# Feed-forward stage: gated product kept in PSUM, with the bank layout and its semaphore waits reassigned

A Trainium2 kernel in raw Bass, reviewed for correctness before it was run.

## The reference

~~~python
import numpy as np
import jax
import jax.numpy as jnp
def _softmax(x, axis=-1):
    return jax.nn.softmax(x, axis=axis)
def _gelu(x):
    return jax.nn.gelu(x, approximate=True)
def _silu(x):
    return jax.nn.silu(x)
def _sigmoid(x):
    return jax.nn.sigmoid(x)
def _layernorm(x, axis=-1, eps=1e-05):
    m = jnp.mean(x, axis=axis, keepdims=True)
    v = jnp.var(x, axis=axis, keepdims=True)
    return (x - m) / jnp.sqrt(v + eps)
def _scatter_add(tgt, idx, src, axis=0):
    return tgt.at[idx].add(src)
def _segment_sum(src, seg, n):
    return jax.ops.segment_sum(src, seg, n)
kernel_name = 'mk_flamingo_gated_d2_seqx_r8_5703f4'
def setup_inputs(seed: int=0):
    np.random.seed(seed)
    _w = jnp.asarray
    def _rec_inputs():
        import jax
        import jax.numpy as jnp
        _rk = jax.random.key(seed)
        x = -0.0005146 + 1 * jax.random.normal(jax.random.fold_in(_rk, 1), (2, 512, 128), jnp.float32)
        _lenS = 512 - jax.random.randint(jax.random.fold_in(_rk, 7), (2,), 0, max(1, 512 // 4) + 1, jnp.int32)
        _lenS2 = 154 - jax.random.randint(jax.random.fold_in(_rk, 8), (2,), 0, max(1, 154 // 4) + 1, jnp.int32)
        _ctx_768P = jax.random.normal(jax.random.fold_in(_rk, 11), (2, 16, 96), jnp.float32)
        _ctx_768c = jax.random.dirichlet(jax.random.fold_in(_rk, 511), 0.3 * jnp.ones((16,), jnp.float32), (2, 154))
        _ctx_768t = jnp.einsum('bsk,bkd->bsd', _ctx_768c, _ctx_768P)
        _ctx_768t = _ctx_768t * jax.lax.rsqrt(jnp.mean(jnp.square(_ctx_768t)) + 1e-12) * 0.953939
        ctx_768 = -0.00040386 + 0.999972 * (_ctx_768t + 0.3 * jax.random.normal(jax.random.fold_in(_rk, 611), (2, 154, 96), jnp.float32))
        _validS = jnp.arange(512)[None, :] < _lenS[:, None]
        _validS2 = jnp.arange(154)[None, :] < _lenS2[:, None]
        _causal = jnp.tril(jnp.ones((512, 512), dtype=bool))
        mask_BxS2_bk0 = jnp.logical_not(jnp.broadcast_to(_validS2[:, :], (2, 154)))
        _g = jax.random.normal(jax.random.fold_in(_rk, 9001), (2, 2), jnp.float32)
        _g = jnp.sign(_g) * jnp.maximum(jnp.abs(_g), 1.0) + (_g == 0) * 1.0
        g_xattn = _g[0]
        g_ffn = _g[1]
        return (x, ctx_768, mask_BxS2_bk0, g_xattn, g_ffn)
    x, ctx_768, mask_BxS2_bk0, g_xattn, g_ffn = _rec_inputs()
    def _L0_xattn_setup():
        import jax, jax.numpy as jnp
        import numpy as np
        DIM_IN, DIM_LAT, DIM_HEAD = (96, 128, 64)
        INNER = max(DIM_LAT, DIM_IN)
        HEADS = INNER // DIM_HEAD
        SCALE = DIM_HEAD ** (-0.5)
        RMS_EPS = 1e-08
        LN_EPS = 1e-05
        def layernorm(x, g, b):
            mu = jnp.mean(x, axis=-1, keepdims=True)
            var = jnp.mean((x - mu) ** 2, axis=-1, keepdims=True)
            return (x - mu) * jax.lax.rsqrt(var + LN_EPS) * g + b
        def rmsnorm(x, gamma):
            norm = jnp.sqrt(jnp.sum(x * x, axis=-1, keepdims=True)) * x.shape[-1] ** (-0.5)
            return x / jnp.maximum(norm, RMS_EPS) * gamma
        key = jax.random.key(seed)
        ks = jax.random.split(key, 12)
        b, n, m = (4, 512, 64)
        x = jax.random.normal(ks[0], (b, n, DIM_IN), jnp.float32)
        latents = jax.random.normal(ks[1], (b, m, DIM_LAT), jnp.float32)
        mask = jax.random.randint(ks[2], (b, n), 0, 2).astype(bool)
        s = lambda k, sh, fan: jax.random.normal(k, sh, jnp.float32) * fan ** (-0.5)
        return {'x': x, 'latents': latents, 'mask': mask, 'ln_x_g': jnp.ones((DIM_IN,), jnp.float32), 'ln_x_b': jnp.zeros((DIM_IN,), jnp.float32), 'ln_l_g': jnp.ones((DIM_LAT,), jnp.float32), 'ln_l_b': jnp.zeros((DIM_LAT,), jnp.float32), 'qn_g': jnp.ones((DIM_HEAD,), jnp.float32), 'kn_g': jnp.ones((DIM_HEAD,), jnp.float32), 'Wq': s(ks[3], (INNER, DIM_LAT), DIM_LAT), 'Wkv': s(ks[4], (2 * INNER, DIM_IN), DIM_IN), 'Wlkv': s(ks[5], (2 * INNER, DIM_LAT), DIM_LAT), 'Wo': s(ks[6], (DIM_LAT, INNER), INNER), 'bo': jnp.zeros((DIM_LAT,), jnp.float32)}
    _L0_xattn_all = _L0_xattn_setup()
    _L0_xattn_in = {k: v for k, v in _L0_xattn_all.items() if k in ('ln_x_g', 'ln_x_b', 'ln_l_g', 'ln_l_b', 'qn_g', 'kn_g', 'Wq', 'Wkv', 'Wlkv', 'Wo', 'bo')}
    del _L0_xattn_all
    def _L0_ffn_setup():
        import jax, jax.numpy as jnp
        import numpy as np
        D_MODEL = 128
        HIDDEN = 512
        NUM_EXPERTS = 8
        TOP_K = 2
        DEPTH = 12
        DEPTH_SCALE = 1.0 / np.sqrt(DEPTH)
        key = jax.random.key(seed)
        k_x, k_r, k_g, k_u, k_d = jax.random.split(key, 5)
        s_in = 1.0 / np.sqrt(D_MODEL)
        s_hid = 1.0 / np.sqrt(HIDDEN)
        return {'x': jax.random.normal(k_x, (2, 256, D_MODEL), dtype=jnp.float32), 'Wr': jax.random.normal(k_r, (D_MODEL, NUM_EXPERTS), dtype=jnp.float32) * s_in, 'Wg': jax.random.normal(k_g, (NUM_EXPERTS, D_MODEL, HIDDEN), dtype=jnp.float32) * s_in, 'Wu': jax.random.normal(k_u, (NUM_EXPERTS, D_MODEL, HIDDEN), dtype=jnp.float32) * s_in, 'Wd': jax.random.normal(k_d, (NUM_EXPERTS, HIDDEN, D_MODEL), dtype=jnp.float32) * s_hid}
    _L0_ffn_all = _L0_ffn_setup()
    _L0_ffn_in = {k: v for k, v in _L0_ffn_all.items() if k in ('Wr', 'Wg', 'Wu', 'Wd')}
    del _L0_ffn_all
    def _L1_xattn_setup():
        import jax, jax.numpy as jnp
        import numpy as np
        N_HEADS = 16
        DIM_EMBED = 128
        DIM_CROSS = 96
        DIM_HEAD = DIM_EMBED // N_HEADS
        key = jax.random.key(seed)
        ks = jax.random.split(key, 10)
        B, Sq, Sk = (8, 512, 77)
        s_e = 1.0 / np.sqrt(DIM_EMBED)
        s_c = 1.0 / np.sqrt(DIM_CROSS)
        return {'x': jax.random.normal(ks[0], (B, Sq, DIM_EMBED), jnp.float32), 'y': jax.random.normal(ks[1], (B, Sk, DIM_CROSS), jnp.float32), 'wq': jax.random.normal(ks[2], (DIM_EMBED, DIM_EMBED), jnp.float32) * s_e, 'bq': jax.random.normal(ks[3], (DIM_EMBED,), jnp.float32) * 0.01, 'wk': jax.random.normal(ks[4], (DIM_CROSS, DIM_EMBED), jnp.float32) * s_c, 'bk': jax.random.normal(ks[5], (DIM_EMBED,), jnp.float32) * 0.01, 'wv': jax.random.normal(ks[6], (DIM_CROSS, DIM_EMBED), jnp.float32) * s_c, 'bv': jax.random.normal(ks[7], (DIM_EMBED,), jnp.float32) * 0.01, 'wo': jax.random.normal(ks[8], (DIM_EMBED, DIM_EMBED), jnp.float32) * s_e, 'bo': jax.random.normal(ks[9], (DIM_EMBED,), jnp.float32) * 0.01}
    _L1_xattn_all = _L1_xattn_setup()
    _L1_xattn_in = {k: v for k, v in _L1_xattn_all.items() if k in ('wq', 'bq', 'wk', 'bk', 'wv', 'bv', 'wo', 'bo')}
    del _L1_xattn_all
    def _L1_ffn_setup():
        import jax, jax.numpy as jnp
        import numpy as np
        D = 128
        E = 12
        HS = 2 * D
        HR = 3 * D
        TAU = 1.5
        def _geglu(h):
            a, g = jnp.split(h, 2, axis=-1)
            return a * jax.nn.gelu(g, approximate=False)
        key = jax.random.key(seed)
        ks = jax.random.split(key, 12)
        def xavier(k, shape):
            fan_in, fan_out = (shape[-2], shape[-1])
            lim = jnp.sqrt(6.0 / (fan_in + fan_out))
            return jax.random.uniform(k, shape, jnp.float32, -lim, lim)
        x = jax.random.normal(ks[0], (2, 128, D), jnp.float32)
        Ws1 = xavier(ks[1], (D, 2 * HS))
        bs1 = jnp.zeros((2 * HS,), jnp.float32)
        Ws2 = xavier(ks[2], (HS, D))
        bs2 = jnp.zeros((D,), jnp.float32)
        We1 = xavier(ks[3], (E, D, 2 * HR))
        be1 = jnp.zeros((E, 2 * HR), jnp.float32)
        We2 = xavier(ks[4], (E, HR, D))
        be2 = jnp.zeros((E, D), jnp.float32)
        Wr = xavier(ks[5], (D, E))
        br = jnp.zeros((E,), jnp.float32)
        return {'x': x, 'Ws1': Ws1, 'bs1': bs1, 'Ws2': Ws2, 'bs2': bs2, 'We1': We1, 'be1': be1, 'We2': We2, 'be2': be2, 'Wr': Wr, 'br': br}
    _L1_ffn_all = _L1_ffn_setup()
    _L1_ffn_in = {k: v for k, v in _L1_ffn_all.items() if k in ('Ws1', 'bs1', 'Ws2', 'bs2', 'We1', 'be1', 'We2', 'be2', 'Wr', 'br')}
    del _L1_ffn_all
    return {'x': x, 'ctx_768': ctx_768, 'mask_BxS2_bk0': mask_BxS2_bk0, 'g_xattn': g_xattn, 'g_ffn': g_ffn, 'L0_xattn_ln_x_g': _L0_xattn_in['ln_x_g'], 'L0_xattn_ln_x_b': _L0_xattn_in['ln_x_b'], 'L0_xattn_ln_l_g': _L0_xattn_in['ln_l_g'], 'L0_xattn_ln_l_b': _L0_xattn_in['ln_l_b'], 'L0_xattn_qn_g': _L0_xattn_in['qn_g'], 'L0_xattn_kn_g': _L0_xattn_in['kn_g'], 'L0_xattn_Wq': _L0_xattn_in['Wq'], 'L0_xattn_Wkv': _L0_xattn_in['Wkv'], 'L0_xattn_Wlkv': _L0_xattn_in['Wlkv'], 'L0_xattn_Wo': _L0_xattn_in['Wo'], 'L0_xattn_bo': _L0_xattn_in['bo'], 'L0_ffn_Wr': _L0_ffn_in['Wr'], 'L0_ffn_Wg': _L0_ffn_in['Wg'], 'L0_ffn_Wu': _L0_ffn_in['Wu'], 'L0_ffn_Wd': _L0_ffn_in['Wd'], 'L1_xattn_wq': _L1_xattn_in['wq'], 'L1_xattn_bq': _L1_xattn_in['bq'], 'L1_xattn_wk': _L1_xattn_in['wk'], 'L1_xattn_bk': _L1_xattn_in['bk'], 'L1_xattn_wv': _L1_xattn_in['wv'], 'L1_xattn_bv': _L1_xattn_in['bv'], 'L1_xattn_wo': _L1_xattn_in['wo'], 'L1_xattn_bo': _L1_xattn_in['bo'], 'L1_ffn_Ws1': _L1_ffn_in['Ws1'], 'L1_ffn_bs1': _L1_ffn_in['bs1'], 'L1_ffn_Ws2': _L1_ffn_in['Ws2'], 'L1_ffn_bs2': _L1_ffn_in['bs2'], 'L1_ffn_We1': _L1_ffn_in['We1'], 'L1_ffn_be1': _L1_ffn_in['be1'], 'L1_ffn_We2': _L1_ffn_in['We2'], 'L1_ffn_be2': _L1_ffn_in['be2'], 'L1_ffn_Wr': _L1_ffn_in['Wr'], 'L1_ffn_br': _L1_ffn_in['br']}
def reference(x, ctx_768, mask_BxS2_bk0, g_xattn, g_ffn, L0_xattn_ln_x_g, L0_xattn_ln_x_b, L0_xattn_ln_l_g, L0_xattn_ln_l_b, L0_xattn_qn_g, L0_xattn_kn_g, L0_xattn_Wq, L0_xattn_Wkv, L0_xattn_Wlkv, L0_xattn_Wo, L0_xattn_bo, L0_ffn_Wr, L0_ffn_Wg, L0_ffn_Wu, L0_ffn_Wd, L1_xattn_wq, L1_xattn_bq, L1_xattn_wk, L1_xattn_bk, L1_xattn_wv, L1_xattn_bv, L1_xattn_wo, L1_xattn_bo, L1_ffn_Ws1, L1_ffn_bs1, L1_ffn_Ws2, L1_ffn_bs2, L1_ffn_We1, L1_ffn_be1, L1_ffn_We2, L1_ffn_be2, L1_ffn_Wr, L1_ffn_br):
    import jax
    import jax.numpy as jnp
    def _L0_xattn_ref(x, latents, mask, ln_x_g, ln_x_b, ln_l_g, ln_l_b, qn_g, kn_g, Wq, Wkv, Wlkv, Wo, bo):
        import jax, jax.numpy as jnp
        import numpy as np
        DIM_IN, DIM_LAT, DIM_HEAD = (96, 128, 64)
        INNER = max(DIM_LAT, DIM_IN)
        HEADS = INNER // DIM_HEAD
        SCALE = DIM_HEAD ** (-0.5)
        RMS_EPS = 1e-08
        LN_EPS = 1e-05
        def layernorm(x, g, b):
            mu = jnp.mean(x, axis=-1, keepdims=True)
            var = jnp.mean((x - mu) ** 2, axis=-1, keepdims=True)
            return (x - mu) * jax.lax.rsqrt(var + LN_EPS) * g + b
        def rmsnorm(x, gamma):
            norm = jnp.sqrt(jnp.sum(x * x, axis=-1, keepdims=True)) * x.shape[-1] ** (-0.5)
            return x / jnp.maximum(norm, RMS_EPS) * gamma
        b, n, _ = x.shape
        m = latents.shape[1]
        xn = layernorm(x, ln_x_g, ln_x_b)
        ln = layernorm(latents, ln_l_g, ln_l_b)
        q = ln @ Wq.T
        kv = jnp.concatenate([xn @ Wkv.T, ln @ Wlkv.T], axis=1)
        k, v = (kv[..., :INNER], kv[..., INNER:])
        split_heads = lambda t: t.reshape(t.shape[0], t.shape[1], HEADS, DIM_HEAD).transpose(0, 2, 1, 3)
        q, k, v = (split_heads(q), split_heads(k), split_heads(v))
        qn = rmsnorm(q, qn_g) * SCALE
        kn = rmsnorm(k, kn_g)
        attn = jnp.einsum('bhid,bhjd->bhij', qn, kn)
        full_mask = jnp.pad(mask, ((0, 0), (0, m)), constant_values=True)
        attn = jnp.where(full_mask[:, None, None, :], attn, -jnp.finfo(attn.dtype).max)
        attn = jax.nn.softmax(attn, axis=-1)
        out = jnp.einsum('bhij,bhjd->bhid', attn, v)
        out = out.transpose(0, 2, 1, 3).reshape(b, m, INNER)
        return out @ Wo.T + bo
    def _L0_ffn_ref(x, Wr, Wg, Wu, Wd):
        import jax, jax.numpy as jnp
        import numpy as np
        D_MODEL = 128
        HIDDEN = 512
        NUM_EXPERTS = 8
        TOP_K = 2
        DEPTH = 12
        DEPTH_SCALE = 1.0 / np.sqrt(DEPTH)
        B, T, C = x.shape
        flat_x = x.reshape(-1, C)
        logits = flat_x @ Wr
        top_vals, top_idx = jax.lax.top_k(logits, TOP_K)
        rw = jax.nn.softmax(top_vals.astype(jnp.float32), axis=-1).astype(x.dtype)
        combine = jnp.sum(rw[..., None] * jax.nn.one_hot(top_idx, NUM_EXPERTS, dtype=x.dtype), axis=1)
        g = jnp.einsum('nc,ech->neh', flat_x, Wg)
        u = jnp.einsum('nc,ech->neh', flat_x, Wu)
        h = jax.nn.silu(g) * u
        eo = jnp.einsum('neh,ehc->nec', h, Wd) * DEPTH_SCALE
        out = jnp.einsum('ne,nec->nc', combine, eo)
        return out.reshape(B, T, C)
    def _L1_xattn_ref(x, y, wq, bq, wk, bk, wv, bv, wo, bo):
        import jax, jax.numpy as jnp
        import numpy as np
        N_HEADS = 16
        DIM_EMBED = 128
        DIM_CROSS = 96
        DIM_HEAD = DIM_EMBED // N_HEADS
        B, Sq, E = x.shape
        H, D = (N_HEADS, DIM_HEAD)
        q = (x @ wq + bq).reshape(B, Sq, H, D).transpose(0, 2, 1, 3)
        k = (y @ wk + bk).reshape(B, -1, H, D).transpose(0, 2, 1, 3)
        v = (y @ wv + bv).reshape(B, -1, H, D).transpose(0, 2, 1, 3)
        scores = jnp.einsum('bhqd,bhkd->bhqk', q, k) / jnp.sqrt(jnp.asarray(D, x.dtype))
        attn = jax.nn.softmax(scores, axis=-1)
        out = jnp.einsum('bhqk,bhkd->bhqd', attn, v)
        out = out.transpose(0, 2, 1, 3).reshape(B, Sq, E)
        return out @ wo + bo
    def _L1_ffn_ref(x, Ws1, bs1, Ws2, bs2, We1, be1, We2, be2, Wr, br):
        import jax, jax.numpy as jnp
        import numpy as np
        D = 128
        E = 12
        HS = 2 * D
        HR = 3 * D
        TAU = 1.5
        def _geglu(h):
            a, g = jnp.split(h, 2, axis=-1)
            return a * jax.nn.gelu(g, approximate=False)
        B, T, Dm = x.shape
        xf = x.reshape(-1, Dm)
        ys = _geglu(xf @ Ws1 + bs1) @ Ws2 + bs2
        logits = (xf @ Wr + br) / TAU
        top_val, top_idx = jax.lax.top_k(logits, 2)
        top_w = jax.nn.softmax(top_val, axis=-1)
        onehot = jax.nn.one_hot(top_idx, E, dtype=x.dtype)
        w = jnp.einsum('nke,nk->ne', onehot, top_w)
        h = jnp.einsum('nd,edh->enh', xf, We1) + be1[:, None, :]
        act = _geglu(h)
        yE = jnp.einsum('enh,ehd->end', act, We2) + be2[:, None, :]
        yr = jnp.einsum('end,ne->nd', yE, w)
        return (ys + yr).reshape(B, T, Dm)
    x = x + jnp.tanh(g_xattn[0]) * _L0_xattn_ref(ctx_768, _layernorm(x, axis=-1), mask_BxS2_bk0, L0_xattn_ln_x_g, L0_xattn_ln_x_b, L0_xattn_ln_l_g, L0_xattn_ln_l_b, L0_xattn_qn_g, L0_xattn_kn_g, L0_xattn_Wq, L0_xattn_Wkv, L0_xattn_Wlkv, L0_xattn_Wo, L0_xattn_bo)
    x = x + jnp.tanh(g_ffn[0]) * _L0_ffn_ref(_layernorm(x, axis=-1), L0_ffn_Wr, L0_ffn_Wg, L0_ffn_Wu, L0_ffn_Wd)
    x = x + jnp.tanh(g_xattn[1]) * _L1_xattn_ref(_layernorm(x, axis=-1), ctx_768, L1_xattn_wq, L1_xattn_bq, L1_xattn_wk, L1_xattn_bk, L1_xattn_wv, L1_xattn_bv, L1_xattn_wo, L1_xattn_bo)
    x = x + jnp.tanh(g_ffn[1]) * _L1_ffn_ref(_layernorm(x, axis=-1), L1_ffn_Ws1, L1_ffn_bs1, L1_ffn_Ws2, L1_ffn_bs2, L1_ffn_We1, L1_ffn_be1, L1_ffn_We2, L1_ffn_be2, L1_ffn_Wr, L1_ffn_br)
    return x
_drawn_inputs = setup_inputs
def setup_inputs(seed=0):
    import zlib
    import numpy as np
    out = dict(_drawn_inputs(seed))
    spreads = {'g_ffn': (-1.0, 0.6),
     'L0_xattn_ln_x_g': (1.0, 0.6),
     'L0_xattn_ln_x_b': (0.0, 0.711),
     'L0_xattn_ln_l_g': (1.0, 0.2),
     'L0_xattn_ln_l_b': (0.0, 0.1),
     'L0_xattn_qn_g': (1.0, 0.6),
     'L0_xattn_kn_g': (1.0, 0.6),
     'L0_xattn_bo': (0.0, 0.1),
     'L1_ffn_bs1': (0.0, 0.1),
     'L1_ffn_bs2': (0.0, 0.1),
     'L1_ffn_be1': (0.0, 0.28),
     'L1_ffn_be2': (0.0, 0.1),
     'L1_ffn_br': (0.0, 0.1)}
    factors = {'L1_xattn_bq': 8.0, 'L1_xattn_bk': 8.0, 'L1_xattn_bv': 4.445, 'L1_xattn_bo': 4.293}
    for name, (base, spread) in spreads.items():
        noise = np.random.default_rng([zlib.crc32(name.encode()), seed]).standard_normal(out[name].shape)
        drawn = base * np.exp(spread * noise) if base else spread * noise
        out[name] = jnp.asarray(drawn.astype(out[name].dtype))
    for name, factor in factors.items():
        out[name] = (out[name] * factor).astype(out[name].dtype)
    return out
~~~

## The kernel before

This version passed the check below.

Parts that the change does not touch are left out, as marked.

~~~python
from contextlib import ExitStack
import concourse.bass as bass
from concourse import mybir
from concourse.alu_op_type import AluOpType as ALU
ACT = mybir.ActivationFunctionType
AX = mybir.AxisListType
F32 = mybir.dt.float32
F32R = mybir.dt.float32r
U8 = mybir.dt.uint8
I32 = mybir.dt.int32
P = 128
B, S, D = 2, 512, 128
T = B * S // P
TB = S // P
N = B * S
CK, DC = 154, 96
KR = CK - P
H0, HD0 = 2, 64
H1, HD1 = 16, 8
G1 = 4
E0, E1 = 8, 12
LN_EPS = 1e-5
RMS_EPS2 = 1e-16
TAU = 1.5
DEPTH_SCALE = 1.0 / 12 ** 0.5
BIG = 1e30
LO = 16
BANKS = 8
COLS = 512
# ... lines 30 to 43 left out
def flamingo(nc, A, out):
    with ExitStack() as ctx:
        def sb(name, shape, dt=F32):
            return ctx.enter_context(nc.sbuf_tensor(name, shape, dt))
        def sem(name):
            return ctx.enter_context(nc.semaphore(name))
# ... lines 50 to 93 left out
        mcol8 = sb("mcol8", [P, 4], U8)
        mcol = sb("mcol", [P, 4])
        pad1 = sb("pad1", [P, 1])
        qkv = sb("qkv", [P, T, 3 * P])
        ckv = sb("ckv", [P, 4, 2 * P])
        ss = sb("ss", [P, T, 4])
        rn = sb("rn", [P, T, 4])
        css = sb("css", [P, 4, 2])
        crn = sb("crn", [P, 4, 2])
        stage = sb("stage", [P, 6144])
        q_s = sb("q_s", [P, 4096], F32R)
        k_a = sb("k_a", [P, 5120], F32R)
        k_b = sb("k_b", [P, 1024], F32R)
        v_a = sb("v_a", [P, 4352])
        v_b = sb("v_b", [P, 1280])
        probs = sb("probs", [P, 4, COLS])
        mx = sb("mx", [P, T, 32])
        mtmp = sb("mtmp", [P, 2, 160])
        small = sb("small", [P, 16, T * 12])
        comb_st = sb("comb_st", [P, T, P])
        combT = sb("combT", [P, N], F32R)
        comb_w = sb("comb_w", [P, T, 13])
        biases = sb("biases", [P, 2, 6])
        selp = sb("selp", [P, 2, P], F32R)
        selpk = sb("selpk", [P, P], F32R)
        raw = sb("raw", [P, 2, 1536])
        wh = sb("wh", [P, 2, 1536], F32R)
        wl = sb("wl", [P, 2, 1536], F32R)
        zh, zl = q_s[:, 0:N], q_s[:, N:2 * N]
        hh = q_s[:, 2 * N:3 * N].rearrange("p (a n) -> p a n", a=2)
        hl = q_s[:, 3 * N:4 * N].rearrange("p (a n) -> p a n", a=2)
        act_out, hid = (qkv[:, :, :].rearrange("p t c -> p (t c)")[:, i * N:(i + 1) * N]
                        .rearrange("p (a n) -> p a n", a=2) for i in range(2))
        yT = qkv[:, :, :].rearrange("p t c -> p (t c)")[:, 2 * N:3 * N]
        oT = zT
        cbs = probs[:, 0:2, :]
        ytmp = probs[:, 2:4, :]
        rcp = act_out
        ps = ctx.enter_context(nc.psum_tensor("ps", [P, BANKS, COLS], F32))
        dve_link, act_link, pool_link = sem("dve_link"), sem("act_link"), sem("pool_link")
        x_in, ctx_in, w0_in, vec_in, w1_in = (sem(n) for n in ("x_in", "ctx_in", "w0_in", "vec_in", "w1_in"))
        const_ready, zeroed = sem("const_ready"), sem("zeroed")
        var_ready, rstd_ready, z_ready, zT_psum, zT_ready = (
            sem(n) for n in ("var_ready", "rstd_ready", "z_ready", "zT_psum", "zT_ready"))
        gate_ready = sem("gate_ready")
        wT_psum, wT_ready, cT_psum, cT_ready, cz_ready = (
            sem(n) for n in ("wT_psum", "wT_ready", "cT_psum", "cT_ready", "cz_ready"))
        proj_psum, proj_used, cproj_psum, cproj_used = (
            sem(n) for n in ("proj_psum", "proj_used", "cproj_psum", "cproj_used"))
        ss_ready, rn_ready = sem("ss_ready"), sem("rn_ready")
        staged, turn_psum, turned_a, turned_v = (sem(n) for n in ("staged", "turn_psum", "turned_a", "turned_v"))
        kv_ready = sem("kv_ready")
        mx_psum, mx_used, zh_ready, zl_ready = (sem(n) for n in ("mx_psum", "mx_used", "zh_ready", "zl_ready"))
        q1_psum, kv1_psum, k1_staged, k1_psum, k1_ready, q1_staged, q1_turned = (
            sem(n) for n in ("q1_psum", "kv1_psum", "k1_staged", "k1_psum", "k1_ready", "q1_staged", "q1_turned"))
        q1_turn_psum, q1_full_psum, q1_full, mx1_psum, mx1_used, shift1_staged = (
            sem(n) for n in ("q1_turn_psum", "q1_full_psum", "q1_full", "mx1_psum", "mx1_used", "shift1_staged"))
        beT_psum, beT_ready, yinit_psum, y_init = (sem(n) for n in ("beT_psum", "beT_ready", "yinit_psum", "y_init"))
        shift_staged, shift_psum, shift_ready = sem("shift_staged"), sem("shift_psum"), sem("shift_ready")
        scores_ready, probs_ready, pv_done = sem("scores_ready"), sem("probs_ready"), sem("pv_done")
        oT_ready, o_psum, res_ready = sem("oT_ready"), sem("o_psum"), sem("res_ready")
        route_psum, gap_ready, e_ready, comb_staged, comb_psum, comb_ready = (
            sem(n) for n in ("route_psum", "gap_ready", "e_ready", "comb_staged", "comb_psum", "comb_ready"))
        y_turned, y_added, out_done = sem("y_turned"), sem("y_added"), sem("out_done")
        ffn_sem = [{n: sem(f"{n}_{i}") for n in (
            "w_in_a", "w_in_b", "w_high", "w_split", "g_ready", "u_ready", "act_ready", "hid_ready", "hh_ready",
            "hl_ready", "down_done", "y_used", "y_summed", "c_ready", "c_copied")} for i in range(2)]
        HEAD_START = {"hid_ready": 1, "down_done": 2, "y_used": 2, "c_copied": 2}
        LAYERS = [Layer(E0, 4, ACT.Silu, 0), Layer(E1, 3, ACT.Gelu, 2)]
        def bcast(ap, *shape):
            return ap.broadcast_to(list(shape))
        def linked(eng, link):
            count = [0]
            def do(ins, wait=True):
                count[0] += 1
                ins.then_inc(link, 1)
                if wait:
                    eng.wait_ge(link, count[0])
            return do
        st_q0 = stage[:, 0:2048].rearrange("p (t h c) -> p t h c", t=T, h=H0)
        st_k0 = stage[:, 2048:6144].rearrange("p (s t h c) -> p s t h c", s=2, t=T, h=H0)
        st_c0 = [x[:, :, :].rearrange("p a (m h c) -> p (a m) h c", m=2, h=H0) for x in (hh, hl)]
        q_s0 = q_s[:, 0:2048].rearrange("p (h n) -> p h n", h=H0)
        k_a0 = k_a[:, :].rearrange("p (s b h k) -> p s b h k", s=2, b=B, h=H0)
        k_b0 = k_b[:, :].rearrange("p (s b h k) -> p s b h k", s=2, b=B, h=H0)
        v_a0 = v_a[:, 0:2560].rearrange("p (t h c) -> p t h c", h=H0, c=P)
        v_b0 = v_b[:, 0:512].rearrange("p (b h c) -> p b h c", b=B, h=H0)
        st_q1 = stage[:, 0:4096].rearrange("p (t h c) -> p t h c", t=T, h=H1)
        st_k1 = stage[:, 4096:6144].rearrange("p (m h c) -> p m h c", m=4, h=H1)
        q_s1 = q_s[:, :].rearrange("p (g n) -> p g n", g=G1)
        k_a1 = k_a[:, 0:4096].rearrange("p (b g j k) -> p b g j k", b=B, g=G1, j=4)
        k_b1 = k_b[:, :].rearrange("p (b g k) -> p b g k", b=B, g=G1)
        v_a1 = v_a[:, :].rearrange("p (b a c) -> p b a c", b=B, a=2)
        v_b1 = v_b[:, :].rearrange("p (b a c) -> p b a c", b=B, a=2)
        block = ctx.enter_context(nc.Block())
        @block.sync
        def _(sp):
            x_rows = A["x"].rearrange("b (t p) d -> p (b t) d", p=P)
            sp.dma_start(xres[:, :, :], x_rows).then_inc(x_in, 16)
# ... lines 193 to 271 left out
        def turned_to0(i):
            if i < 4:
                h, c = divmod(i, 2)
                return q_s0[:, h, c * COLS:(c + 1) * COLS].rearrange("p (a k) -> p a k", a=4)
            if i < 12:
                part, b, h = (i - 4) // 4, (i - 4) // 2 % 2, (i - 4) % 2
# ... lines 278 to 312 left out
        def _(pool):
# ... lines 314 to 323 left out
            for q in ffn_sem:
                for name, count in HEAD_START.items():
                    pool.sem_inc(q[name], count)
            def power(count, dst, exponents, x=None):
# ... lines 328 to 331 left out
            power(2, rstd[:, :], half[:, 0:T])
            for x in (hh, hl):
                pool.memset(x[:, :, :].bitcast(F32), 0.0).then_inc(zeroed, 1)
            pool.memset(v_a[:, 0:2560], 1.0).then_inc(zeroed, 1)
# ... lines 336 to 356 left out
            def ffn(layer, between):
                L, q = LAYERS[layer], ffn_sem[layer]
                width = 3 * L.blocks * P
                def split(e, k, b, w):
                    pool.wait_ge(q[("w_in_a", "w_in_b")[b]], 48 * (k + 1))
                    pool.tensor_tensor(wh[:, b, 0:w], raw[:, b, 0:w], zero[:, 0:1].broadcast_to([P, w]), ALU.add)\
                        .then_inc(q["w_high"], 1)
                    expert = slice(e, e + 1) if isinstance(e, int) else bass.ds(e, 1)
                    pool.tensor_copy(selp[:, b:b + 1, :], sel[:, expert, :])
                    if layer == 1:
                        cols = slice(6 * e, min(6 * e + 6, 76)) if isinstance(e, int) else bass.ds(6 * e, 6)
                        pool.tensor_copy(biases[:, b, 0:4 if isinstance(e, int) and e == E1 else 6], beT[:, cols])
                    pool.wait_ge(q["w_high"], e + 1)
                    pool.tensor_tensor(wl[:, b, 0:w], raw[:, b, 0:w], wh[:, b, 0:w].bitcast(F32),
                                       ALU.subtract).then_inc(q["w_split"], 1)
                def add_y(m, n):
                    pool.wait_ge(q["y_used"], m + 3)
                    pool.wait_ge(q["y_summed"], m + 1)
                    part = yT[:, n * COLS:(n + 1) * COLS]
                    pool.tensor_tensor(part, part, ytmp[:, n, :], ALU.add).then_inc(q["y_summed"], 1)
                if layer == 1:
                    pool.wait_ge(beT_ready, 1)
                    pool.wait_ge(ffn_sem[0]["down_done"], LAYERS[0].pairs * LAYERS[0].steps + 2)
                for e in range(2):
                    split(e, 0, e, width)
                between()
                with pool.Fori(0, L.pairs - 1) as k:
                    for b in range(2):
                        for n in range(2):
                            add_y(4 * k + 2 * b + n, n)
                        pool.wait_ge(q["down_done"], L.steps * k + (b + 1) * 2 * L.blocks + 2)
                        split(2 * k + 2 + b, k + 1, b, width)
                k = L.pairs - 1
                for b in range(2):
                    for n in range(2):
                        add_y(4 * k + 2 * b + n, n)
                    if b == 0 and L.shared_blocks:
                        pool.wait_ge(q["down_done"], L.steps * k + 2 * L.blocks + 2)
                        split(2 * k + 2, k + 1, 0, 3 * L.shared_blocks * P)
                if L.shared_blocks:
# ... lines 397 to 404 left out
                pool.memset(v_b[:, :], 0.0).then_inc(zeroed, 1)
                pool.memset(k_a[:, :].bitcast(F32), 0.0).then_inc(zeroed, 1)
            def before_layer1():
                power(7, rstd[:, :], half[:, 0:T])
                pool.wait_ge(y_init, 2)
                pool.sem_inc(ffn_sem[1]["y_summed"], 2)
            ffn(0, before_layer0)
            power(6, rstd[:, :], half[:, 0:T])
            ffn(1, before_layer1)
        @block.scalar
        def _(act):
            def copy(dst, src):
                return act.activation(dst, src, ACT.Copy)
            def ffn(layer):
                L, q = LAYERS[layer], ffn_sem[layer]
                def gate(k, s, last):
                    u, j, blocks = L.place(s, last)
                    g = L.steps * k + s
                    act.wait_ge(q["g_ready"], g + 1)
                    act.wait_ge(q["hid_ready"], max(g, 1) if isinstance(g, int) else g)
                    bias = 0.0
                    if layer == 1:
                        act.wait_ge(q["w_split"], 2 * k + u // 2 + 1)
                        bias = biases[:, (u // 2) % 2, blocks + j:blocks + j + 1]
                    act.activation(act_out[:, s % 2, :], ps[:, s % 2, :], L.function, bias=bias)\
                        .then_inc(q["act_ready"], 1)
                def high(k, s, last):
                    u, j, blocks = L.place(s, last)
                    g = L.steps * k + s
                    act.wait_ge(q["hid_ready"], g + 2)
                    act.wait_ge(q["down_done"], g + 1)
                    copy(hh[:, s % 2, :], hid[:, s % 2, :]).then_inc(q["hh_ready"], 1)
                    if j == 0:
                        m, n = 4 * k + u, u % 2
                        act.wait_ge(q["c_ready"], m + 1)
                        act.wait_ge(q["y_used"], m + 1)
                        copy(cbs[:, n, :], ps[:, 6 + n, :]).then_inc(q["c_copied"], 1)
                gate(0, 0, False)
                with act.Fori(0, L.pairs - 1) as k:
                    for s in range(L.steps):
                        high(k, s, False)
                        gate(k, s + 1, False)
                k = L.pairs - 1
                for s in range(L.last_steps()):
                    high(k, s, True)
                    if s + 1 < L.last_steps():
                        gate(k, s + 1, True)
            def exponentials(units, base, bias_of):
                for u in range(units):
                    act.wait_ge(scores_ready, base + u + 1)
                    if u >= 4:
                        act.wait_ge(pv_done, base + u - 3)
                    act.activation(probs[:, u % 4, :], ps[:, u % 4, :], ACT.Exp, bias=bias_of(u))\
                        .then_inc(probs_ready, 1)
            def turned_tokens(count, first_bank, parts):
                for m in range(2):
                    act.wait_ge(zT_psum, count + m + 1)
                    cols = slice(m * COLS, (m + 1) * COLS)
                    copy(zT[:, cols], ps[:, first_bank + m, :]).then_inc(zT_ready, 1)
                    if parts:
                        copy(zh[:, cols], ps[:, first_bank + m, :]).then_inc(zh_ready, 1)
            def gap_exponential(count):
                act.wait_ge(gap_ready, count)
                act.activation(small[:, 15, 0:T], small[:, 15, 0:T], ACT.Exp).then_inc(e_ready, 1)
            def combine_columns(count):
                for m in range(2):
                    act.wait_ge(comb_psum, count + m + 1)
                    copy(combT[:, m * COLS:(m + 1) * COLS], ps[:, 5 + m, :]).then_inc(comb_ready, 1)
            act.wait_ge(vec_in, N_VEC)
            act.activation(tg[:, :], gates[:, :], ACT.Tanh).then_inc(gate_ready, 1)
            act.wait_ge(wT_psum, 1)
            copy(wcat[:, :], ps[:, 2, 0:3 * P])
            copy(wkvT[:, :], ps[0:DC, 3, 0:2 * P])
            copy(woT[:, :], ps[:, 3, 2 * P:3 * P]).then_inc(wT_ready, 1)
            act.wait_ge(cT_psum, 1)
            act.wait_ge(zeroed, 3)
            gain, shift = colv[0:DC, 2:3], colv[0:DC, 3:4]
            act.activation(cT[:, 0:2, :], ps[0:DC, 4, 0:2 * P].rearrange("p (b k) -> p b k", b=B), ACT.Identity,
                           scale=gain, bias=shift)
            copy(rT[:, 0:2, :], ps[0:DC, 5, 0:2 * P].rearrange("p (b k) -> p b k", b=B))
            for b in range(B):
                left = slice(2 * P + 32 * b, 2 * P + 32 * b + KR)
# ... lines 487 to 489 left out
                for j in range(4):
                    last = copy(rT[:, 2 + b, 32 * j:32 * j + KR], ps[0:DC, 5, left])
            last.then_inc(cT_ready, 1)
            for m in range(2):
                act.wait_ge(zT_psum, m + 1)
                act.activation(zT[:, m * COLS:(m + 1) * COLS], ps[:, m, :], ACT.Identity,
                               scale=colv[:, 0:1], bias=colv[:, 1:2]).then_inc(zT_ready, 1)
            act.wait_ge(cproj_psum, 1)
            for m in range(2):
                copy(ckv[:, 2 * m:2 * m + 2, :], ps[:, 6 + m, :].rearrange("p (b c) -> p b c", b=B))\
                    .then_inc(cproj_used, 1)
            for t in range(T):
                act.wait_ge(proj_psum, t + 1)
                copy(qkv[:, t, :], ps[:, t % 4, 0:3 * P]).then_inc(proj_used, 1)
            act.wait_ge(zeroed, 7)
            act.wait_ge(proj_used, T)
            for b in range(B):
                for h in range(H0):
                    vals = slice(2 * P + HD0 * h, 2 * P + HD0 * h + HD0)
                    copy(v_a0[:, 5 * b + 1:5 * b + 5, h, 0:HD0], qkv[:, TB * b:TB * b + TB, vals])
            act.wait_ge(cproj_used, 2)
            for b in range(B):
                copy(v_a0[:, 5 * b, :, 0:HD0], ckv[:, b, P:2 * P].rearrange("p (h c) -> p h c", h=H0))
                for h in range(H0):
                    rows = slice(64 * h, 64 * h + 64)
                    last = copy(v_b0[rows, b, h, 0:HD0], ckv[rows, 2 + b, P + HD0 * h:P + HD0 * h + HD0])
            last.then_inc(kv_ready, 1)
            for i in range(0, 16, 2):
                act.wait_ge(turn_psum, i + 1)
                copy(turned_to0(i), turned_bank0(i)).then_inc(turned_a, 1)
            for m in range(2):
                act.wait_ge(shift_psum, m + 1)
                copy(combT[:, m * COLS:(m + 1) * COLS], ps[:, m, :]).then_inc(shift_ready, 1)
            def bias0(u):
                b, r = divmod(u, 11)
# ... lines 525 to 532 left out
            act.wait_ge(beT_psum, 1)
            copy(beT[:, :], ps[:, 7, 0:76]).then_inc(beT_ready, 1)
            turned_tokens(4, 0, False)
            def queries(done, t):
                copy(q_s1[:, :, t * P:(t + 1) * P], ps[:, 6 if done is q1_turned else 7, :]
                     .rearrange("p (g k) -> p g k", g=G1)).then_inc(done, 1)
            for t in range(T + 1):
                if t < T:
                    act.wait_ge(q1_turn_psum, t + 1)
                    queries(q1_turned, t)
                if t >= 2:
                    act.wait_ge(q1_full_psum, t - 1)
                    queries(q1_full, t - 2)
            act.wait_ge(q1_full_psum, T)
            queries(q1_full, T - 1)
            exponentials(40, 22, lambda u: pad1[:, :] if u % 5 == 4 else 0.0)
            turned_tokens(6, 2, True)
            gap_exponential(2)
            combine_columns(2)
            for m in range(2):
                act.wait_ge(yinit_psum, m + 1)
                copy(yT[:, m * COLS:(m + 1) * COLS], ps[:, (4, 7)[m], :]).then_inc(y_init, 1)
            ffn(1)
        @block.tensor
        def _(pe):
            def turn(dst, src, rows=P):
                return pe.transpose(dst, src, ident[0:rows, 0:rows])
            def ffn(layer):
                L, q = LAYERS[layer], ffn_sem[layer]
                def up(k, s, last):
                    u, j, blocks = L.place(s, last)
                    g = L.steps * k + s
                    e, b, n = 2 * k + u // 2, (u // 2) % 2, u % 2
                    if j == 0 and n == 0:
                        pe.wait_ge(q["w_split"], e + 1)
                    if not isinstance(g, int) or g >= 2:
                        pe.wait_ge(q["act_ready"], g - 1)
                        pe.wait_ge(q["hid_ready"], g)
                    cols = slice(n * COLS, (n + 1) * COLS)
                    for bank, at, done in ((s % 2, layer, "g_ready"), (2 + s % 2, 1 - layer, "u_ready")):
                        w = slice((at * blocks + j) * P, (at * blocks + j + 1) * P)
                        pe.matmul(ps[:, bank, :], wl[:, b, w], zh[:, cols], start=True, stop=False)
                        pe.matmul(ps[:, bank, :], wh[:, b, w], zl[:, cols], start=False, stop=False)
                        pe.matmul(ps[:, bank, :], wh[:, b, w], zh[:, cols], start=False, stop=True)\
                            .then_inc(q[done], 1)
                def down(k, s, last):
                    u, j, blocks = L.place(s, last)
                    g = L.steps * k + s
                    m, b, n = 4 * k + u, (u // 2) % 2, u % 2
                    if j == 0:
                        pe.wait_ge(q["c_copied"], m + 1)
                        pe.matmul(ps[:, 6 + n, :], selp[:, b, :], combT[:, n * COLS:(n + 1) * COLS],
                                  start=True, stop=True).then_inc(q["c_ready"], 1)
                        pe.wait_ge(q["y_used"], m + 1)
                    pe.wait_ge(q["hh_ready"], g + 1)
                    pe.wait_ge(q["hl_ready"], g + 1)
                    w = slice((2 * blocks + j) * P, (2 * blocks + j + 1) * P)
                    bank = ps[:, 4 + n, :]
                    pe.matmul(bank, wl[:, b, w], hh[:, s % 2, :], start=(j == 0), stop=False)
                    pe.matmul(bank, wh[:, b, w], hl[:, s % 2, :], start=False, stop=False)
                    pe.matmul(bank, wh[:, b, w], hh[:, s % 2, :], start=False, stop=(j == blocks - 1))\
                        .then_inc(q["down_done"], 1)
                up(0, 0, False)
                up(0, 1, False)
                with pe.Fori(0, L.pairs - 1) as k:
                    for s in range(L.steps):
                        up(k, s + 2, False)
                        down(k, s, False)
                k = L.pairs - 1
                for s in range(L.last_steps()):
                    if s + 2 < L.last_steps():
                        up(k, s + 2, True)
                    down(k, s, True)
            def turn_tokens(index, first_bank):
                for t in range(T):
                    pe.wait_ge(z_ready, T * index + t + 1)
                    last = turn(ps[:, first_bank + t // 4, t % 4 * P:(t % 4 + 1) * P], z[:, t, :])
                    if t % 4 == 3:
                        last.then_inc(zT_psum, 1)
            def attend(units, base, scores, values):
                def score(u):
                    if u >= 4:
                        pe.wait_ge(probs_ready, base + u - 3)
                    scores(u, ps[:, u % 4, :]).then_inc(scores_ready, 1)
                score(0)
                score(1)
                for u in range(units):
                    if u + 2 < units:
                        score(u + 2)
# ... lines 622 to 663 left out
            pe.wait_ge(cz_ready, 4)
            for bank, src in ((4, ctx_z), (5, ctx_rows)):
                for b in range(B):
                    turn(ps[0:DC, bank, b * P:(b + 1) * P], src[:, b, :])
                    last = turn(ps[0:DC, bank, 2 * P + 32 * b:2 * P + 32 * b + KR], src[0:KR, 2 + b, :], KR)
            last.then_inc(cT_psum, 1)
            turn_tokens(0, 0)
# ... lines 671 to 684 left out
            for i in range(16):
                pe.wait_ge(staged, 2 if i < 4 else 3)
                if i >= 8:
                    done = turned_v if i % 2 else turned_a
                    pe.wait_ge(done, (i - 8) // 2 + 1)
                for a in range(4):
                    last = turn(ps[:, i % 8, a * P:(a + 1) * P], turned_from0(i, a))
# ... lines 692 to 707 left out
            for t in range(T):
                last = turn(ps[:, t // 4, t % 4 * P:(t % 4 + 1) * P], comb_st[:, t, :])
                if t % 4 == 3:
                    last.then_inc(shift_psum, 1)
            def scores0(u, bank):
                b, r = divmod(u, 11)
                heads = (0, 1) if r == 10 else (r // 5,)
                n = slice(b * COLS, (b + 1) * COLS)
                for i, h in enumerate(heads):
                    for part in range(2):
                        k = k_b0[:, part, b, h, :] if r == 10 else k_a0[:, part, b, h, r % 5 * P:(r % 5 + 1) * P]
                        last = pe.matmul(bank, k, q_s0[:, h, n], start=(i == 0 and part == 0), stop=False)
                if r == 10:
                    last = pe.matmul(bank, selpk[:, :], combT[:, n], start=False, stop=True)
                else:
                    last = pe.matmul(bank, sel[:, heads[0], :], combT[:, n], start=False, stop=True)
                return last
            def values0(u, p):
# ... lines 726 to 765 left out
            pe.wait_ge(k1_ready, 4)
            def turn_queries(t, bank, done):
                for g in range(G1):
                    last = turn(ps[:, bank, g * P:(g + 1) * P],
                                st_q1[:, t, 4 * g:4 * g + 4, :].rearrange("p h c -> p (h c)"))
                last.then_inc(done, 1)
            def full_queries(t):
                pe.wait_ge(shift1_staged, t + 1)
# ... lines 774 to 787 left out
            full_queries(T - 1)
            def scores1(u, bank):
                b, r = divmod(u, 20)
                g, j = divmod(r, 5)
                k = k_b1[:, b, g, :] if j == 4 else k_a1[:, b, g, j, :]
                return pe.matmul(bank, k, q_s1[:, g, b * COLS:(b + 1) * COLS], start=True, stop=True)
            def values1(u, p):
                b, r = divmod(u, 20)
# ... lines 796 to 810 left out
            for m in range(2):
                pe.matmul(ps[:, (4, 7)[m], :], be2[:, :], combT[:, m * COLS:(m + 1) * COLS].bitcast(F32),
                          start=True, stop=True).then_inc(yinit_psum, 1)
            pe.wait_ge(y_init, 2)
# ... lines 815 to 817 left out
        def _(dve):
# ... lines 819 to 839 left out
            def divide_by_sums(layer, units):
                for b in range(B):
                    dve.wait_ge(pv_done, 22 * layer + units * (b + 1))
                    for i in range(2):
                        bank = ps[:, 4 + 2 * b + i, :]
                        do(dve.reciprocal(rcp[0:64, i, :], bank[64:P, :]))
                        dve.tensor_tensor(oT[64 * i:64 * i + 64, b * COLS:(b + 1) * COLS], bank[0:64, :],
                                          rcp[0:64, i, :], ALU.mult).then_inc(oT_ready, 1)
            def add_attention(layer):
# ... lines 849 to 853 left out
            def low_tokens(layer):
                for m in range(2):
                    dve.wait_ge(zh_ready, 2 * layer + m + 1)
                    cols = slice(m * COLS, (m + 1) * COLS)
                    dve.tensor_tensor(zl[:, cols], ps[:, 2 + m, :], zh[:, cols].bitcast(F32), ALU.subtract)\
                        .then_inc(zl_ready, 1)
# ... lines 860 to 872 left out
                else:
                    do(dve.tensor_tensor(v(0), logits, br[:, :].unsqueeze(1).broadcast_to([P, T, experts]), ALU.add))
                    do(dve.tensor_scalar(v(0), v(0), 1.0 / TAU, None, ALU.mult))
                for i, source in ((0, 0), (1, 5)):
                    do(dve.tensor_reduce(row(13 + i), v(source), AX.X, ALU.max))
                    do(dve.tensor_tensor(v(3), v(source), over(13 + i), ALU.is_equal))
                    do(dve.tensor_tensor(v(3), v(3), first, ALU.mult))
                    do(dve.tensor_reduce(row(4), v(3), AX.X, ALU.max))
                    do(dve.tensor_tensor(v(1 + i), v(3), over(4), ALU.is_equal))
                    if i == 0:
                        do(dve.scalar_tensor_tensor(out=v(5), in0=v(1), scalar=-BIG, in1=v(0), op0=ALU.mult, op1=ALU.add))
                dve.tensor_tensor(row(15), row(14), row(13), ALU.subtract).then_inc(gap_ready, 1)
                dve.wait_ge(e_ready, layer + 1)
                do(dve.tensor_scalar(row(6), row(15), 1.0, None, ALU.add))
                do(dve.reciprocal(row(7), row(6)))
                scale = DEPTH_SCALE if layer == 0 else 1.0
                do(dve.tensor_scalar(row(7), row(7), tg[:, 2 + layer:3 + layer], scale, ALU.mult, ALU.mult))
                do(dve.tensor_tensor(row(8), row(15), row(7), ALU.mult))
                do(dve.tensor_tensor(v(9), v(1), over(7), ALU.mult))
                do(dve.tensor_tensor(v(10), v(2), over(8), ALU.mult))
                cols = LAYERS[layer].all_experts
                w = comb_w[:, :, 0:cols]
                do(dve.tensor_tensor(comb_w[:, :, 0:experts], v(9), v(10), ALU.add))
                if cols > experts:
                    do(dve.tensor_copy(comb_w[:, :, experts:cols], tg[:, 3:4].unsqueeze(1).broadcast_to([P, T, 1])))
                do(dve.tensor_copy(comb_st[:, :, 0:cols].bitcast(F32R), w))
                dve.tensor_tensor(comb_st[:, :, LO:LO + cols].bitcast(F32R), w, comb_st[:, :, 0:cols], ALU.subtract)\
                    .then_inc(comb_staged, 1)
            def ffn(layer):
                L, q = LAYERS[layer], ffn_sem[layer]
                def multiply(k, s, last):
                    u, j, blocks = L.place(s, last)
                    g = L.steps * k + s
                    dve.wait_ge(q["act_ready"], g + 1)
                    dve.wait_ge(q["u_ready"], g + 1)
                    if not isinstance(g, int) or g >= 2:
                        dve.wait_ge(q["hh_ready"], g - 1)
                        dve.wait_ge(q["hl_ready"], g - 1)
                    if layer == 0:
                        ins = dve.tensor_tensor(hid[:, s % 2, :], ps[:, 2 + s % 2, :], act_out[:, s % 2, :], ALU.mult)
                    else:
                        ins = dve.scalar_tensor_tensor(
                            out=hid[:, s % 2, :], in0=ps[:, 2 + s % 2, :], scalar=biases[:, (u // 2) % 2, j:j + 1],
                            in1=act_out[:, s % 2, :], op0=ALU.add, op1=ALU.mult)
                    ins.then_inc(q["hid_ready"], 1)
                def low(k, s):
                    g = L.steps * k + s
                    dve.wait_ge(q["hh_ready"], g + 1)
                    dve.wait_ge(q["down_done"], g + 1)
                    dve.tensor_tensor(hl[:, s % 2, :], hid[:, s % 2, :], hh[:, s % 2, :].bitcast(F32),
                                      ALU.subtract).then_inc(q["hl_ready"], 1)
                def weigh(k, u, end):
                    m, n = 4 * k + u, u % 2
                    dve.wait_ge(q["down_done"], L.steps * k + end + 2)
                    dve.wait_ge(q["c_copied"], m + 3)
                    dve.wait_ge(q["y_summed"], m + 1)
                    dve.tensor_tensor(ytmp[:, n, :], ps[:, 4 + n, :], cbs[:, n, :], ALU.mult).then_inc(q["y_used"], 1)
                multiply(0, 0, False)
                low(0, 0)
                multiply(0, 1, False)
                with dve.Fori(0, L.pairs - 1) as k:
                    for s in range(1, L.steps + 1):
                        low(k, s)
                        multiply(k, s + 1, False)
                        if s % L.blocks == 0:
                            weigh(k, s // L.blocks - 1, s)
                k, total = L.pairs - 1, L.last_steps()
                for s in range(1, total + 1):
                    if s < total:
                        low(k, s)
                    if s + 1 < total:
                        multiply(k, s + 1, True)
                    u, j, blocks = L.place(s - 1, True)
                    if j == blocks - 1:
                        weigh(k, u, s)
            def add_result(layer):
                for m in range(2):
                    dve.wait_ge(y_turned, 2 * layer + m + 1)
                    part = xres[:, 4 * m:4 * m + 4, :].rearrange("p t d -> p (t d)")
                    dve.tensor_tensor(part, part, ps[:, m, :], ALU.add).then_inc(y_added, 1)
                dve.wait_ge(y_added, 2 * layer + 2)
            do(dve.memset(crstd[:, :], 1.0))
            dve.wait_ge(ctx_in, 32)
            statistics(ctx_rows, cstats, cmv, [(P, 0), (P, 1), (KR, 2), (KR, 3)])
            do(dve.tensor_scalar(crstd[:, 0:2], cmv[:, 0:2, 1:2].rearrange("p a o -> p (a o)"), LN_EPS, None, ALU.add))
            dve.tensor_scalar(crstd[0:KR, 2:4], cmv[0:KR, 2:4, 1:2].rearrange("p a o -> p (a o)"), LN_EPS, None,
                              ALU.add).then_inc(var_ready, 1)
            dve.wait_ge(rstd_ready, 1)
# ... lines 961 to 990 left out
            dve.wait_ge(proj_used, T)
            qk = qkv[:, :, 0:2 * P].rearrange("p t (h c) -> p t h c", h=4)
            sq = stage[:, 0:2048].rearrange("p (t h c) -> p t h c", t=T, h=4)
            do(dve.tensor_tensor(sq, qk, qk, ALU.mult))
# ... lines 995 to 1068 left out
            for m in range(2):
                dve.wait_ge(q1_psum, m + 1)
                dst = qkv[:, 4 * m:4 * m + 4, 0:P]
                do(dve.scalar_tensor_tensor(out=dst, in0=ps[:, 2 + m, :].rearrange("p (t c) -> p t c", t=4),
                                            scalar=HD1 ** -0.5, in1=b1[:, 0, :].unsqueeze(1).broadcast_to([P, 4, P]),
# ... lines 1074 to 1080 left out
            for i in range(4):
                dve.wait_ge(k1_psum, i + 1)
                bank = ps[:, (6, 7, 4, 5)[i], :].rearrange("p (g k) -> p g k", g=G1)
                if i >= 2:
                    dve.tensor_copy(k_b1[:, i - 2, :, :], bank).then_inc(k1_ready, 1)
                    continue
                for j in range(4):
                    rows = slice(32 * j, 32 * j + 32)
                    last = dve.tensor_copy(k_a1[rows, i, :, j, :], bank[rows, :, :])
                last.then_inc(k1_ready, 1)
            for t in range(T):
# ... lines 1092 to 1110 left out
_INS = ["x", "ctx_768", "mask_BxS2_bk0", "g_xattn", "g_ffn", "L0_xattn_ln_x_g", "L0_xattn_ln_x_b",
# ... lines 1112 to 1116 left out
def kernel(**inputs):
# ... lines 1118 to 1122 left out
    for name in _INS:
        a = np.ascontiguousarray(inputs[name])
        arrays[f"in_{name}"] = a
        aps[name] = nc.dram_tensor(f"in_{name}", a.shape, mybir.dt.from_np(a.dtype), kind="ExternalInput").ap()
    out = nc.dram_tensor("out_x", (B, S, D), F32, kind="ExternalOutput").ap()
# ... lines 1128 to 1131 left out
~~~

## The change

The gated product of each feed-forward step is no longer stored in a separate SBUF buffer `hid`. VectorE multiplies in place in the PSUM bank that holds the up projection, and the high and low float32r parts are taken from that bank. The up projection now rotates over four banks (2 to 5). The down projection and the combine row each shrink to one bank (6 and 7). The waits move by the matching amounts, and `hl_ready` gets a head start of 2 so that it can release the up banks.

~~~diff
--- before.py
+++ after.py
@@ -121,10 +121,9 @@
         wl = sb("wl", [P, 2, 1536], F32R)
         zh, zl = q_s[:, 0:N], q_s[:, N:2 * N]
         hh = q_s[:, 2 * N:3 * N].rearrange("p (a n) -> p a n", a=2)
         hl = q_s[:, 3 * N:4 * N].rearrange("p (a n) -> p a n", a=2)
-        act_out, hid = (qkv[:, :, :].rearrange("p t c -> p (t c)")[:, i * N:(i + 1) * N]
-                        .rearrange("p (a n) -> p a n", a=2) for i in range(2))
+        act_out = qkv[:, :, :].rearrange("p t c -> p (t c)")[:, 0:N].rearrange("p (a n) -> p a n", a=2)
         yT = qkv[:, :, :].rearrange("p t c -> p (t c)")[:, 2 * N:3 * N]
         oT = zT
         cbs = probs[:, 0:2, :]
         ytmp = probs[:, 2:4, :]
@@ -157,9 +156,9 @@
         y_turned, y_added, out_done = sem("y_turned"), sem("y_added"), sem("out_done")
         ffn_sem = [{n: sem(f"{n}_{i}") for n in (
             "w_in_a", "w_in_b", "w_high", "w_split", "g_ready", "u_ready", "act_ready", "hid_ready", "hh_ready",
             "hl_ready", "down_done", "y_used", "y_summed", "c_ready", "c_copied")} for i in range(2)]
-        HEAD_START = {"hid_ready": 1, "down_done": 2, "y_used": 2, "c_copied": 2}
+        HEAD_START = {"hid_ready": 1, "hl_ready": 2, "down_done": 2, "y_used": 2, "c_copied": 2}
         LAYERS = [Layer(E0, 4, ACT.Silu, 0), Layer(E1, 3, ACT.Gelu, 2)]
         def bcast(ap, *shape):
             return ap.broadcast_to(list(shape))
         def linked(eng, link):
@@ -432,14 +431,14 @@
                     u, j, blocks = L.place(s, last)
                     g = L.steps * k + s
                     act.wait_ge(q["hid_ready"], g + 2)
                     act.wait_ge(q["down_done"], g + 1)
-                    copy(hh[:, s % 2, :], hid[:, s % 2, :]).then_inc(q["hh_ready"], 1)
+                    copy(hh[:, s % 2, :], ps[:, 2 + s % 4, :]).then_inc(q["hh_ready"], 1)
                     if j == 0:
                         m, n = 4 * k + u, u % 2
                         act.wait_ge(q["c_ready"], m + 1)
                         act.wait_ge(q["y_used"], m + 1)
-                        copy(cbs[:, n, :], ps[:, 6 + n, :]).then_inc(q["c_copied"], 1)
+                        copy(cbs[:, n, :], ps[:, 7, :]).then_inc(q["c_copied"], 1)
                 gate(0, 0, False)
                 with act.Fori(0, L.pairs - 1) as k:
                     for s in range(L.steps):
                         high(k, s, False)
@@ -566,11 +565,11 @@
                     if j == 0 and n == 0:
                         pe.wait_ge(q["w_split"], e + 1)
                     if not isinstance(g, int) or g >= 2:
                         pe.wait_ge(q["act_ready"], g - 1)
-                        pe.wait_ge(q["hid_ready"], g)
+                        pe.wait_ge(q["hl_ready"], g - 1)
                     cols = slice(n * COLS, (n + 1) * COLS)
-                    for bank, at, done in ((s % 2, layer, "g_ready"), (2 + s % 2, 1 - layer, "u_ready")):
+                    for bank, at, done in ((s % 2, layer, "g_ready"), (2 + s % 4, 1 - layer, "u_ready")):
                         w = slice((at * blocks + j) * P, (at * blocks + j + 1) * P)
                         pe.matmul(ps[:, bank, :], wl[:, b, w], zh[:, cols], start=True, stop=False)
                         pe.matmul(ps[:, bank, :], wh[:, b, w], zl[:, cols], start=False, stop=False)
                         pe.matmul(ps[:, bank, :], wh[:, b, w], zh[:, cols], start=False, stop=True)\
@@ -579,16 +578,16 @@
                     u, j, blocks = L.place(s, last)
                     g = L.steps * k + s
                     m, b, n = 4 * k + u, (u // 2) % 2, u % 2
                     if j == 0:
-                        pe.wait_ge(q["c_copied"], m + 1)
-                        pe.matmul(ps[:, 6 + n, :], selp[:, b, :], combT[:, n * COLS:(n + 1) * COLS],
+                        pe.wait_ge(q["c_copied"], m + 2)
+                        pe.matmul(ps[:, 7, :], selp[:, b, :], combT[:, n * COLS:(n + 1) * COLS],
                                   start=True, stop=True).then_inc(q["c_ready"], 1)
-                        pe.wait_ge(q["y_used"], m + 1)
+                        pe.wait_ge(q["y_used"], m + 2)
                     pe.wait_ge(q["hh_ready"], g + 1)
-                    pe.wait_ge(q["hl_ready"], g + 1)
+                    pe.wait_ge(q["hl_ready"], g + 3)
                     w = slice((2 * blocks + j) * P, (2 * blocks + j + 1) * P)
-                    bank = ps[:, 4 + n, :]
+                    bank = ps[:, 6, :]
                     pe.matmul(bank, wl[:, b, w], hh[:, s % 2, :], start=(j == 0), stop=False)
                     pe.matmul(bank, wh[:, b, w], hl[:, s % 2, :], start=False, stop=False)
                     pe.matmul(bank, wh[:, b, w], hh[:, s % 2, :], start=False, stop=(j == blocks - 1))\
                         .then_inc(q["down_done"], 1)
@@ -900,34 +899,33 @@
                     .then_inc(comb_staged, 1)
             def ffn(layer):
                 L, q = LAYERS[layer], ffn_sem[layer]
                 def multiply(k, s, last):
+                    bank = ps[:, 2 + s % 4, :]
                     u, j, blocks = L.place(s, last)
                     g = L.steps * k + s
                     dve.wait_ge(q["act_ready"], g + 1)
                     dve.wait_ge(q["u_ready"], g + 1)
-                    if not isinstance(g, int) or g >= 2:
-                        dve.wait_ge(q["hh_ready"], g - 1)
-                        dve.wait_ge(q["hl_ready"], g - 1)
                     if layer == 0:
-                        ins = dve.tensor_tensor(hid[:, s % 2, :], ps[:, 2 + s % 2, :], act_out[:, s % 2, :], ALU.mult)
+                        ins = dve.tensor_tensor(bank, bank, act_out[:, s % 2, :], ALU.mult)
                     else:
                         ins = dve.scalar_tensor_tensor(
-                            out=hid[:, s % 2, :], in0=ps[:, 2 + s % 2, :], scalar=biases[:, (u // 2) % 2, j:j + 1],
+                            out=bank, in0=bank, scalar=biases[:, (u // 2) % 2, j:j + 1],
                             in1=act_out[:, s % 2, :], op0=ALU.add, op1=ALU.mult)
                     ins.then_inc(q["hid_ready"], 1)
                 def low(k, s):
                     g = L.steps * k + s
+                    dve.wait_ge(q["hid_ready"], g + 2)
                     dve.wait_ge(q["hh_ready"], g + 1)
                     dve.wait_ge(q["down_done"], g + 1)
-                    dve.tensor_tensor(hl[:, s % 2, :], hid[:, s % 2, :], hh[:, s % 2, :].bitcast(F32),
+                    dve.tensor_tensor(hl[:, s % 2, :], ps[:, 2 + s % 4, :], hh[:, s % 2, :].bitcast(F32),
                                       ALU.subtract).then_inc(q["hl_ready"], 1)
                 def weigh(k, u, end):
                     m, n = 4 * k + u, u % 2
                     dve.wait_ge(q["down_done"], L.steps * k + end + 2)
                     dve.wait_ge(q["c_copied"], m + 3)
                     dve.wait_ge(q["y_summed"], m + 1)
-                    dve.tensor_tensor(ytmp[:, n, :], ps[:, 4 + n, :], cbs[:, n, :], ALU.mult).then_inc(q["y_used"], 1)
+                    dve.tensor_tensor(ytmp[:, n, :], ps[:, 6, :], cbs[:, n, :], ALU.mult).then_inc(q["y_used"], 1)
                 multiply(0, 0, False)
                 low(0, 0)
                 multiply(0, 1, False)
                 with dve.Fori(0, L.pairs - 1) as k:
~~~

## The check

The check is the build for the chip, then a run in the instruction-level simulator with its race detector on. The run must end, and the outputs must be finite and agree with the reference within bounds. The ways it can end:

A. it passes
B. a data race: two accesses to the same memory (SBUF, PSUM or DRAM) that nothing orders, a PSUM bank conflict among them
C. a semaphore race: a wait that different increments can meet, or an increment or clear that is not ordered with a wait and can change what the wait sees
D. deadlock or hang: instructions wait on each other for ever, whether the build finds the cycle, the simulator stops, or the run times out
E. NaN or inf turns up in an output or on the way
F. wrong values: finite, but they differ from the reference by more than the check allows
G. a read of memory that was never written or still holds another tile's data, or an access out of bounds
H. the build refuses the kernel: no space, an operand or instruction that the hardware rules do not allow, or a check of the builder such as low-precision accumulation
I. the chip stops the program with an error

## The review, before the run

The review takes the up banks first, then banks 6 and 7, the waits for progress, the stage edges and the operand rules. `Layer` is not shown. From its uses, `steps` is 16 for layer 0 and 12 for layer 1, and both last pairs have 16 steps. Both step counts are multiples of 4, so `2 + s % 4` agrees with the global step g across trips and for `s + 2` past the trip's end.

**Banks 2–5.**
- The chain is PE `up(g)` → `u_ready` → DVE `multiply(g)` → `hid_ready` → ACT `high(g)` → `hh_ready` → DVE `low(g)` → `hl_ready` → PE `up(g+4)`.
- `up(g)` waits `hl_ready >= g - 1`. With a head start of 2, `low(g-4)` brings the count to 2 + (g-4) + 1 = g-1, which is exact.
- For g = 2 and 3 the head start alone meets the wait, and those banks are fresh in this stage.
- `low` waits for `hh_ready`, so ACT's read of the bank is also ordered before PE's next write. No two engines share a bank unordered.
- `multiply` may drop its `hh_ready` and `hl_ready` waits, because `u_ready` already implies the bank was released.

**Banks 0–1.** `act_ready >= g - 1` means `gate(g-2)` is done. The dropped `hid_ready` wait protected only the old up bank. `act_out` is still guarded by ACT's own `hid_ready` wait.

**hh and hl.**
- `down(g)` waits `hl_ready >= g + 3`, which is 2 + (g+1), so `low(g)` is done.
- `high` and `low` wait `down_done >= g + 1`, so `down(g-2)` is done. That in turn implies `low(g-2)` has finished reading `hh`.

**Bank 6.** The first `down` of unit m waits `y_used >= m + 2`, which means `weigh(m-1)` is done (2 + m). `weigh` waits for the last `down` of its unit.

**Bank 7.** `c_copied >= m + 2` means the copy for unit m-1 is done. `cbs` and `ytmp` stay two deep with their old waits.

**Deadlock.** The single down bank is the tightest place. At layer 0, s = 4, m = 1:
- PE issues the combine matmul (`c_copied >= 3`, met by the copy in `high(0)`), then waits `y_used >= 3`.
- `weigh(0)` sits behind `low(4)` and `multiply(5)` on DVE.
- `low(4)` needs `high(4)`, which needs `down(2)`. `multiply(5)` needs `gate(5)`, which follows ACT's combine copy.
- That copy needs `c_ready >= 2`, already issued, and `y_used >= 2`, the head start. `up(5)` ran before `down(3)`.
- `weigh(0)` needs `down_done >= 6`, which is `down(3)`. No cycle exists.
- The shared expert has the same shape at s = 12 and s = 14. The pool's split for b = 1 waits for `weigh` of unit 4k+3, and PE needs that weight only at `up(steps + 2*blocks)`.

**Head start.** Pool adds 2 to `hl_ready` in the same early loop as the other head starts. DVE's first increment follows later pool work, so the increments are ordered.

**Stage edges.**
- Bank 4 is now written by `up(2)`, earlier than the old `down(0)`. In layer 1 PE waits `y_init >= 2`, which frees banks 4 and 7.
- In layer 0 the old first combine matmul overwrote bank 6, a bank `combine_columns` reads. The unseen code likely already waits for `comb_ready`, which also covers bank 5 and the earlier logits reads.
- After `ffn(0)`, PE's last `down` has waited for every `low`. Only `weigh` can still be reading, and it reads bank 6. Turning `yT` needs the final `y_summed`, which covers that read.

**Operands.** Each DVE instruction has one PSUM tensor input, and the in-place output is fp32. The Trainium skill's "PSUM — Partial Sum Buffer" page allows both. Each accumulation group opens with `start=True` in its own bank, so the earlier DVE write cannot leak into a sum. `hh` and `hl` are still written as float32r.

**Numerics.** The product stays fp32, so the split is unchanged.

**Least trust.** The unseen PE code after `ffn(0)` deserves the least trust: a write to bank 6 before waiting for `y_summed` would race with the last `weigh`. The visible bank choices (bias transpose in 7, keys in 6 and 7 only after staging) make this unlikely. A leftover use of `hid` in unseen lines is a smaller risk.

A 88%, B 5%, C 1%, D 2%, E 0.5%, F 1%, G 0.5%, H 1.5%, I 0.5%
Forecast: A.

## The result

The version passed the check.

## Which parts matter

Each of these was run through the same check:

- the change without its part at lines 583 to 590 (from `pe.wait_ge(q["c_copied"], m + 1)`) of the kernel before: failed with a data race ("RaceCondition: Single-core race (core 0) / WRITE(q_s) without proper synchronization with prior op READ(q_s) which is PE instruction #301, but this WRITE is only synchronized with PE instructions through #286. / Prior Instruction I-1803 :  PE Matmult out=[dt.float32@ps_set+2048:[[4096, 128], [1, 512]]] in=[dt.float32r@q_s_set+3072:[[4096, 128], [1, 512]], dt.float32r@wh_set+1024:[[3072, 128], [1, 128]]] start_tensor_calc=False stop_tensor_calc=False tile_size=(128, 128) tile_position=(0, 0) ")

## Why

The pass rests first on one rule carried through the change. `hl_ready` now starts at 2, and every wait on it counts from there.

**`hl` between VectorE and PE.**
- `low(g)` writes `hl[:, s % 2, :]`, and `down(g)` reads it.
- After `low(g)` the count is 2 + (g + 1), which is what `pe.wait_ge(q["hl_ready"], g + 3)` asks for.
- The run without the `down` hunk shows the slip. With the old `g + 1`, the head start alone meets the wait at g = 0 (2 ≥ 1), so `down(0)` can read `hl` before `low(0)` writes it.
- `low(0)` does not hold back either, because its `down_done >= 1` is met by that semaphore's own head start.
- The tool's operands fit. `q_s_set+3072` is 3N, so `hl[:, 0, :]`. `wh_set+1024` is weight block 8, which is `2 * blocks + 0` in layer 0. `ps_set+2048` is the old bank 4.
- The numbers fit too, if only matmuls are counted. `low(0)` is ordered after the last matmul of `up(0)`. Then come 6 of `up(1)`, 6 of `up(2)`, the combine matmul and two of `down(0)`: 15, the distance from #286 to #301.

**Banks 2–5.**
- PE fills bank `2 + s % 4`, VectorE multiplies in place, and ACT and then VectorE read it.
- `up(g)` reuses the bank of g - 4. `low(g-4)` brings `hl_ready` to g - 1, exactly what `pe.wait_ge(q["hl_ready"], g - 1)` asks for. `low` has itself waited for `hh_ready`, so ACT's read is covered.
- The `act_ready` wait in `up` seems to give the same order: `gate(g-2)` follows `high(g-3)`, which waits for `multiply(g-3)`, and that stands after `low(g-4)` on VectorE. So an `hl_ready` wait one lower need not race (not run).
- The step counts, 16 and 12, are multiples of 4, so the bank number agrees across trips.

**Banks 6 and 7.**
- With one bank each, unit m must wait for unit m - 1.
- `y_used >= m + 2` means `weigh(m-1)` has read bank 6. `c_copied >= m + 2` means the copy of unit m - 1 has left bank 7.
- With `m + 1`, the `y_used` wait would stop at unit m - 2 and leave `weigh(m-1)` unordered (not run).
- The `c_copied` wait at `m + 1` would also stop at unit m - 2, but the copy of unit m - 1 looks already ordered: it stands on ACT before the last `high` of that unit, and the `down` of that step waited for its `hh_ready` (not run).

**Progress.**
- In `down`, the combine matmul stands before `pe.wait_ge(q["y_used"], m + 2)`. On ACT, the combine copy stands before the next `gate`. On VectorE, `weigh(m-1)` stands after the `multiply` that needs that gate.
- Because the combine matmul is issued first, `c_ready` arrives, then the copy, the gate, the multiply and the weigh.
- With the wait above the combine matmul, PE would wait for `weigh`, `weigh` for the gate, and the gate for that matmul: a cycle (not run).

**Sums.** Each up and down group opens with `start=True` in its bank, so the in-place VectorE write cannot enter a later sum.

**Not settled.** The run left out the whole `down` hunk and stopped at its first race. It therefore speaks only for the raised `hl_ready` wait, by the operands and the count above. The `c_copied` and `y_used` waits and the move to banks 6 and 7 rest on counting. The new `hid_ready` wait in `low` looks already implied, since `hh_ready >= g + 1` follows `high(g)`, which waited for `hid_ready >= g + 2`; a run without it was not made. The hand-over into and out of each feed-forward stage lies partly in lines left out, so only the pass vouches for it.

## On a chip

No chip run is shown. The Trainium skill's page "PSUM — Partial Sum Buffer" says that two engines on one bank and quadrant at once raise an error and can corrupt data. The change lets PE, ScalarE and VectorE take turns on banks 2–5, so the semaphore order counted from the code must also hold under real timing.

## The review in hindsight

The forecast was right. The deciding step was to recount the waits against the new head start: "`down(g)` waits `hl_ready >= g + 3`, which is 2 + (g+1), so `low(g)` is done." The run with the old `down` lines failed on exactly that buffer, `hl` inside `q_s`.

The count for the up banks, "2 + (g-4) + 1 = g-1, which is exact", was equally sound. The progress trace used real numbers and noticed that PE issues the combine matmul before it waits on `y_used`, which is what keeps the single bank 6 from closing a cycle.

For the stage edges it inferred an unseen `comb_ready` wait, and it said so. No real flaw shows.

## What to carry to other kernels

When a semaphore gains a head start, every existing wait that is kept must rise by the same amount to name the same event. A wait left at its old number is met too early, at first by the head start alone, and here that became a data race on the buffer it guarded.
When a double buffer shrinks to one bank, recount each wait so that it names the last reader of the unit just before. Then check that the producer issues whatever that reader depends on before it blocks.
